# A change to a kernel

A Trainium2 kernel in Tile. Each change is traced through the code before it is run; then its result is given, and at the end why.

## The kernel

This version passes the check below.

~~~python
import math
from contextlib import ExitStack
import concourse.bass as bass
import concourse.tile as tile
from concourse import mybir
from concourse.masks import make_identity
from concourse._compat import with_exitstack
F32 = mybir.dt.float32
AF = mybir.ActivationFunctionType
ALU = mybir.AluOpType
AX = mybir.AxisListType
PSUM = bass.MemoryType.PSUM
P = 128
D = 512
NT = 256
T = NT // P
DC = D // P
H = 16
HD = D // H
Q = H // 4
JC = 512
SUB = JC // P
NPRE = 9
LN_EPS = 1e-5
SCALE = 1.0 / math.sqrt(HD)
HB = D // 2
(R_L0X_B, R_L0A_BV, R_L0A_BO, R_L1X_BV, R_L1X_BO, R_L1A_BV, R_L1A_BO, R_LN_G, R_LN_B) = range(9)
C_L0A_BQ, C_L0A_BK, C_L1X_BQ, C_L1X_BK, C_L1A_BQ, C_L1A_BK = range(6)
NCOLS = 6
@with_exitstack
def perceiver_kernel(
    ctx: ExitStack,
    tc: tile.TileContext,
    x_d, ctx_d, rows_d, cols_d, gate_rows_d,
    l0x_w_d, l0a_wqkv_d, l0a_wo_d, l0g_w_d, l0e_d,
    l1x_w_d, l1a_wqkv_d, l1a_wo_d, l1g_w_d, l1e_d, l1b1_d, l1b2_d,
    out_d,
):
    nc = tc.nc
    NCH = ctx_d.shape[0]
    NE0 = l0e_d.shape[0] - 1
    I0 = 384
    IC0 = I0 // P
    NE1, NHF = l1e_d.shape[0], l1e_d.shape[1]
    FH = l1b1_d.shape[2] // NHF * P
    FC = FH // P
    const = ctx.enter_context(tc.tile_pool(name="const", bufs=1))
    work = ctx.enter_context(tc.tile_pool(name="work", bufs=2))
    small = ctx.enter_context(tc.tile_pool(name="small", bufs=4))
    psum = ctx.enter_context(tc.tile_pool(name="psum", bufs=2, space=PSUM))
    ring = [f"b{k}" for k in range(6)]
    def take(what, shape=None):
        home = ring.pop(0)
        return psum.tile(shape or [P, 512], F32, tag=home, name=f"ps_{what}", bufs=1), home
    def give(home):
        ring.append(home)
    def ps_mm(shape=None):
        tile, home = take("mm", shape)
        give(home)
        return tile
    ps_sc = ps_mm
    def ps_ac(shape=None):
        return psum.tile(shape or [P, 512], F32, tag="ac", name="ps_ac", bufs=2)
    ctx_scope = ExitStack()
    kvp = ctx_scope.enter_context(tc.tile_pool(name="kvp", bufs=3, side="right"))
    dram = ctx_scope.enter_context(
        tc.tile_pool(name="dram", bufs=1, space=bass.MemoryType.DRAM)
    )
    early_scope = ExitStack()
    early = early_scope.enter_context(tc.tile_pool(name="early", bufs=2, side="right"))
    l0_scope = ExitStack()
    l0 = l0_scope.enter_context(tc.tile_pool(name="l0", bufs=1))
    x = const.tile([P, T, D], F32, name="x")
    nc.sync.dma_start(out=x, in_=x_d.rearrange("(t p) d -> p t d", p=P))
    rows = {}
    def load_rows(pool, first, last):
        part = pool.tile([P, last + 1 - first, D], F32, name=f"rows{first}")
        nc.gpsimd.dma_start(out=part, in_=rows_d[first : last + 1].partition_broadcast(P))
        for k in range(first, last + 1):
            rows[k] = part[:, k - first, :]
    load_rows(kvp, R_L1X_BV, R_L1X_BO)
    grow = const.tile([P, NE0 + NE1], F32, name="grow")
    nc.gpsimd.dma_start(out=grow, in_=gate_rows_d.partition_broadcast(P))
    cols = const.tile([P, NCOLS, DC], F32, name="cols")
    nc.gpsimd.dma_start(out=cols, in_=cols_d)
    l0g_w = const.tile([P, DC, NE0], F32, name="l0g_w")
    nc.gpsimd.dma_start(out=l0g_w, in_=l0g_w_d)
    l1g_w = const.tile([P, DC, NE1], F32, name="l1g_w")
    nc.gpsimd.dma_start(out=l1g_w, in_=l1g_w_d)
    l1b1 = const.tile([P, NE1, NHF * FC], F32, name="l1b1")
    nc.gpsimd.dma_start(out=l1b1, in_=l1b1_d)
    ident = const.tile([P, P], F32, name="ident")
    make_identity(nc, ident)
    eps = const.tile([P, 1], F32, name="eps")
    nc.vector.memset(eps, LN_EPS)
    tri = const.tile([P, NE0, NE0], F32, name="tri")
    nc.gpsimd.memset(tri, 1.0)
    nc.gpsimd.affine_select(
        out=tri, in_=tri, compare_op=ALU.is_ge, fill=0.0, base=-1,
        pattern=[[1, NE0], [-1, NE0]], channel_multiplier=0,
    )
    band = const.tile([P, 2 * P], F32, name="band")
    nc.gpsimd.memset(band, 0.0)
    nc.gpsimd.affine_select(
        out=band, in_=band, compare_op=ALU.is_ge, fill=-1e30, base=-1,
        pattern=[[1, 2 * P]], channel_multiplier=-1,
    )
    nc.gpsimd.affine_select(
        out=band, in_=band, compare_op=ALU.is_ge, fill=-1e30, base=P,
        pattern=[[-1, 2 * P]], channel_multiplier=1,
    )
    halves = const.tile([P, P], F32, name="halves")
    nc.gpsimd.memset(halves, 0.0)
    nc.gpsimd.memset(halves[0:64, 64:128], -9e15)
    nc.gpsimd.memset(halves[64:128, 0:64], -9e15)
    class InOrder:
        def __lshift__(self, ins):
            tc.keep_in_program_order(ins)
    queue = InOrder()
    def norm_stats(src):
        st = small.tile([P, 6], F32, tag="bn_st", name="bn_st")
        nc.vector.bn_stats(out=st, in_=src)
        mv = small.tile([P, 2], F32, tag="bn_mv", name="bn_mv")
        nc.vector.bn_aggr(out=mv, in_=st)
        sd = small.tile([P, 1], F32, tag="bn_sd", name="bn_sd")
        nc.scalar.activation(sd, mv[:, 1:2], AF.Sqrt, bias=eps)
        rs = small.tile([P, 1], F32, tag="bn_rs", name="bn_rs")
        nc.vector.reciprocal(rs, sd)
        return mv[:, 0:1], rs
    def norm_T(roll=0, fill=None):
        xT = work.tile([P, DC, NT], F32, tag="xT", name="xT", bufs=1)
        for t in range(T):
            mean, rs = norm_stats(x[:, t, :])
            xn = work.tile([P, D], F32, tag="xn", name="xn")
            nc.vector.tensor_scalar(xn, x[:, t, :], mean, rs, ALU.subtract, ALU.mult)
            if t == 0 and fill:
                fill(2)
            tp = ps_mm([P, DC, P])
            for dc in range(DC):
                queue << nc.tensor.transpose(tp[:, dc, :], xn[:, dc * P : (dc + 1) * P], ident)
            at = (t * P - roll) % NT
            first = min(P, NT - at)
            nc.vector.tensor_copy(xT[:, :, at : at + first], tp[:, :, :first])
            if first < P:
                nc.vector.tensor_copy(xT[:, :, : P - first], tp[:, :, first:])
        return xT
    def add_rows(t, ps, row):
        tmp = work.tile([P, D], F32, tag="tmp", name="tmp")
        nc.vector.tensor_add(tmp, ps, rows[row])
        nc.vector.tensor_add(x[:, t, :], x[:, t, :], tmp)
    def feature_major(res, w, f0, xT, col, scale=None):
        for fc in range(DC):
            ps = ps_mm([P, NT])
            for dc in range(DC):
                queue << nc.tensor.matmul(
                    ps, w[:, dc, f0 + fc * P : f0 + (fc + 1) * P], xT[:, dc, :],
                    start=dc == 0, stop=dc == DC - 1,
                )
            b = cols[:, col, fc : fc + 1]
            if scale is None:
                nc.vector.tensor_scalar(res[:, fc, :], ps, b, None, ALU.add)
            else:
                nc.vector.tensor_scalar(res[:, fc, :], ps, b, scale, ALU.add, ALU.mult)
    def project_out(oT, w, row):
        for t in range(T):
            ps = ps_mm()
            for dc in range(DC):
                queue << nc.tensor.matmul(
                    ps, oT[:, dc, t * P : (t + 1) * P], w[:, dc, :],
                    start=dc == 0, stop=dc == DC - 1,
                )
            add_rows(t, ps, row)
    def self_attention(xT, wo, col_q, row_v, row_o, blocks, load_qkv, roll=0, fill=None):
        fill = fill or (lambda n: None)
        with tc.tile_pool(name="sa", bufs=1) as sa:
            v = sa.tile([P, T, D], F32, name="v_sa")
            oT = sa.tile([P, DC, NT], F32, name="oT")
            qT = sa.tile([P, DC, NT], F32, name="qT_sa")
            kT = sa.tile([P, DC, NT], F32, name="kT_sa")
            with tc.tile_pool(name="saw", bufs=1) as saw:
                wqkv = load_qkv(saw)
                xT = xT()
                feature_major(qT, wqkv, 0, xT, col_q)
                feature_major(kT, wqkv, D, xT, col_q + 1)
                for t in range(T):
                    ps = ps_mm()
                    for dc in range(DC):
                        queue << nc.tensor.matmul(
                            ps, xT[:, dc, t * P : (t + 1) * P], wqkv[:, dc, 2 * D : 3 * D],
                            start=dc == 0, stop=dc == DC - 1,
                        )
                    nc.vector.tensor_add(v[:, t, :], ps, rows[row_v])
            with tc.tile_pool(name="sas", bufs=2) as sas:
                attention_blocks(sas, qT, kT, v, oT, blocks, roll, fill)
            fill(1)
            project_out(oT, wo, row_o)
    def attention_blocks(sas, qT, kT, v, oT, blocks, roll, fill):
        def weights(t, qp):
            keys, mask = blocks[t]
            k0, nk = keys[0] * P, len(keys) * P
            mask_b = mask.unsqueeze(1).to_broadcast([P, 2, nk])
            sc = [ps_sc([P, 2, 256]) for _ in range(4)]
            for i in range(2):
                for r in range(4):
                    part = slice(32 * r, 32 * r + 32)
                    queue << nc.tensor.matmul(
                        sc[r][:, i, :nk],
                        qT[part, 2 * qp + i, t * P : (t + 1) * P],
                        kT[part, 2 * qp + i, k0 : k0 + nk],
                        start=True, stop=True,
                    )
            e = sas.tile([P, 4, 2, nk], F32, tag="e_sa", name="e_sa", padded_shape=[P, 4, 2, 256])
            nm = small.tile([P, 4, 2], F32, tag="nm_sa", name="nm_sa")
            sm = small.tile([P, 4, 2], F32, tag="sm_sa", name="sm_sa")
            for r in range(4):
                s = sas.tile([P, 2, nk], F32, tag="s_sa", name="s_sa", padded_shape=[P, 2, 256])
                nc.vector.scalar_tensor_tensor(
                    s, sc[r][:, :, :nk], SCALE, mask_b, ALU.mult, ALU.add
                )
                nc.vector.tensor_reduce(nm[:, r, :], s, AX.X, ALU.max, negate=True)
                for i in range(2):
                    nc.scalar.activation(
                        e[:, r, i, :], s[:, i, :], AF.Exp, bias=nm[:, r, i : i + 1],
                        accum_out=sm[:, r, i : i + 1],
                    )
            rc = small.tile([P, 4, 2], F32, tag="rc_sa", name="rc_sa")
            nc.vector.reciprocal(rc, sm)
            for r in range(4):
                nc.vector.tensor_mul(
                    e[:, r], e[:, r], rc[:, r].unsqueeze(2).to_broadcast([P, 2, nk])
                )
            return e
        def attend(t, qp, e):
            keys, _ = blocks[t]
            pT = sas.tile([P, 4, 2, 2, P], F32, tag="pT", name="pT", bufs=1)
            for r in range(4):
                tp = ps_ac([P, 2, 2, P])
                for i in range(2):
                    for kb in range(len(keys)):
                        queue << nc.tensor.transpose(tp[:, i, kb, :], e[:, r, i, kb * P : (kb + 1) * P], ident)
                nc.any.tensor_copy(pT[:, r, :, : len(keys), :], tp[:, :, : len(keys), :])
            av = ps_mm([P, 2, P])
            for i in range(2):
                for kb, kt in enumerate(keys):
                    for r in range(4):
                        h = 4 * (2 * qp + i) + r
                        queue << nc.tensor.matmul(
                            av[32 * r : 32 * r + 32, i, :],
                            v[:, kt, h * HD : (h + 1) * HD],
                            pT[:, r, i, kb, :],
                            start=kb == 0 and i == 0, stop=kb == len(keys) - 1,
                            skip_group_check=True,
                        )
            at = (t * P + roll) % NT
            first = min(P, NT - at)
            q2 = slice(2 * qp, 2 * qp + 2)
            nc.vector.tensor_copy(oT[:, q2, at : at + first], av[:, :, :first])
            if first < P:
                nc.vector.tensor_copy(oT[:, q2, : P - first], av[:, :, first:])
        pending = None
        for t in range(T):
            for qp in range(Q // 2):
                e = weights(t, qp)
                fill(2 if pending is None else 1)
                if pending is not None:
                    attend(*pending)
                pending = (t, qp, e)
        fill(1)
        attend(*pending)
    def top_k_mask(vals, n, k):
        other = vals.unsqueeze(1).to_broadcast([P, n, n])
        own = vals.unsqueeze(2).to_broadcast([P, n, n])
        gt = work.tile([P, n, n], F32, tag="tk_gt", name="tk_gt")
        nc.vector.tensor_tensor(gt, other, own, ALU.is_gt)
        eq = work.tile([P, n, n], F32, tag="tk_eq", name="tk_eq")
        nc.vector.tensor_tensor(eq, other, own, ALU.is_equal)
        nc.vector.tensor_mul(eq, eq, tri[:, :n, :n])
        nc.vector.tensor_add(gt, gt, eq)
        rank = small.tile([P, n], F32, tag="tk_rank", name="tk_rank")
        nc.vector.tensor_reduce(rank, gt, AX.X, ALU.add)
        mask = small.tile([P, n], F32, tag="tk_mask", name="tk_mask")
        nc.vector.tensor_scalar(mask, rank, float(k), None, ALU.is_lt)
        return mask
    def gate_logits(xT, t, w, n):
        ps = ps_mm([P, n])
        for dc in range(DC):
            queue << nc.tensor.matmul(
                ps, xT[:, dc, t * P : (t + 1) * P], w[:, dc, :],
                start=dc == 0, stop=dc == DC - 1,
            )
        return ps
    def quarter(t, i, j):
        return t[:, 2 * i : 2 * i + 2, HB * j : HB * (j + 1)]
    wq7 = kvp.tile([P, 2, 7, 2, HB], F32, name="wq7", bufs=1)
    W_A11, W_A12, W_A22, W_S1, W_S2, W_S3, W_S4 = range(7)
    def load_weights(k, matrix):
        for j, part in ((0, W_A11), (1, W_A12)):
            nc.sync.dma_start(out=wq7[:, k, part], in_=l1x_w_d[:, matrix, 2 * j : 2 * j + 2, :HB])
        a21 = early.tile([P, 2, HB], F32, tag="a21", name="a21")
        nc.sync.dma_start(out=a21, in_=l1x_w_d[:, matrix, 0:2, HB:])
        nc.sync.dma_start(out=wq7[:, k, W_A22], in_=l1x_w_d[:, matrix, 2:4, HB:])
        w = wq7[:, k]
        nc.vector.tensor_add(w[:, W_S1], a21, w[:, W_A22])
        nc.vector.tensor_sub(w[:, W_S2], w[:, W_S1], w[:, W_A11])
        nc.vector.tensor_sub(w[:, W_S3], w[:, W_A11], a21)
        nc.vector.tensor_sub(w[:, W_S4], w[:, W_A12], w[:, W_S2])
    def key_bias(i):
        return cols[:, C_L1X_BK, 2 * i : 2 * i + 2].unsqueeze(2).to_broadcast([P, 2, HB])
    def value_bias(i):
        return rows[R_L1X_BV][:, HB * i : HB * (i + 1)].unsqueeze(1).to_broadcast([P, 2, HB])
    dbk = kvp.tile([P, 2], F32, name="dbk", bufs=1)
    nc.vector.tensor_sub(dbk, cols[:, C_L1X_BK, 2:4], cols[:, C_L1X_BK, 0:2])
    dbv = kvp.tile([P, HB], F32, name="dbv", bufs=1)
    nc.vector.tensor_sub(dbv, rows[R_L1X_BV][:, HB:], rows[R_L1X_BV][:, :HB])
    def chunk_sums(ct):
        ts = kvp.tile([P, 4, 2, HB], F32, tag="ts", name="ts", bufs=2)
        def steps():
            b11, b12, b21, b22 = (quarter(ct, i, j) for i in range(2) for j in range(2))
            for k, (a, b) in enumerate(((b12, b11), (b22, ts[:, 0]), (b22, b12), (ts[:, 1], b21))):
                queue << nc.gpsimd.tensor_sub(ts[:, k], a, b)
                yield
        return ts, steps()
    def seven(ct, ts, out, is_key):
        w = wq7[:, 0 if is_key else 1]
        def times(a, b):
            ps, home = take("kv", [P, 2, HB])
            fixed, moving = (w[:, a], b) if is_key else (b, w[:, a])
            for m in range(2):
                for d in range(2):
                    queue << nc.tensor.matmul(
                        ps[:, m, :], fixed[:, d, m * P : (m + 1) * P], moving[:, d, :],
                        start=d == 0, stop=d == 1,
                    )
            return ps, home
        def c(i, j):
            return quarter(out, i, j) if is_key else quarter(out, j, i)
        bias, more = (key_bias(0), dbk.unsqueeze(2)) if is_key else (value_bias(0), dbv.unsqueeze(1))
        c11, c12, c21, c22 = c(0, 0), c(0, 1), c(1, 0), c(1, 1)
        for a, b, uses in (
            (W_A11, quarter(ct, 0, 0), ((c11, bias),)),
            (W_S2, ts[:, 1], ((c12, c11),)),
            (W_A12, quarter(ct, 1, 0), ((c11, c11),)),
            (W_S3, ts[:, 2], ((c21, c21),)),
            (W_S1, ts[:, 0], ((c22, c21), (c12, c12))),
            (W_S4, quarter(ct, 1, 1), ((c12, c12),)),
            (W_A22, ts[:, 3], ((c21, c21),)),
        ):
            ps, home = times(a, b)
            for to, old in uses:
                queue << nc.vector.tensor_tensor(
                    to, old, ps, ALU.subtract if a == W_A22 else ALU.add
                )
            if a == W_S2:
                queue << nc.gpsimd.tensor_add(c21, c12, more.to_broadcast([P, 2, HB]))
            give(home)
            yield
    csum = const.tile([P, DC, NCH], F32, name="csum")
    kv_d = [dram.tile([2, P, DC * JC], F32, name=f"kv{c}") for c in range(NPRE)]
    summed = set()
    def chunk_sum(c, ct):
        if c in summed:
            return
        summed.add(c)
        if c % 3 == 0:
            nc.vector.tensor_reduce(csum[:, :, c], ct, AX.X, ALU.add)
        else:
            for dc in range(DC):
                junk = early.tile([P, JC], F32, tag="junk", name="junk")
                nc.scalar.activation(junk, ct[:, dc, :], AF.Identity, accum_out=csum[:, dc, c : c + 1])
    def load_sum(c):
        ct = kvp.tile([P, DC, JC], F32, tag="ct", name="ct")
        nc.sync.dma_start(out=ct, in_=ctx_d[c])
        chunk_sum(c, ct)
    def early_load(c):
        if c < FIRST:
            ct = early.tile([P, DC, JC], F32, tag="ck", name="ck")
        else:
            ct = kvp.tile([P, DC, JC], F32, tag="ct", name="ct")
        nc.sync.dma_start(out=ct, in_=ctx_d[c])
        chunk_sum(c, ct)
        ts, steps = chunk_sums(ct)
        for _ in steps:
            pass
        return ct, ts
    def early_chunk(c, ct, ts):
        kT = kvp.tile([P, DC, JC], F32, tag="kT", name="kT", bufs=2)
        yield from seven(ct, ts, kT, True)
        nc.gpsimd.dma_start(out=kv_d[c][0], in_=kT.rearrange("p c j -> p (c j)"))
        v = kvp.tile([P, SUB, D], F32, tag="v", name="v", bufs=2)
        yield from seven(ct, ts, v, False)
        nc.gpsimd.dma_start(out=kv_d[c][1], in_=v.rearrange("p s d -> p (s d)"))
    FIRST = 7
    load_weights(0, 1)
    first = [early_load(0)]
    load_weights(1, 2)
    load_rows(l0, R_L0X_B, R_L0A_BO)
    first.append(early_load(1))
    rest = list(range(FIRST, NCH))
    for c in range(FIRST):
        units = early_chunk(c, *first[c])
        n = min(8, len(rest)) if c + 1 < FIRST else len(rest)
        for k in range(14):
            for c2 in rest[n * k // 14 : n * (k + 1) // 14]:
                load_sum(c2)
            next(units, 0)
        for _ in units:
            pass
        rest = rest[n:]
        if c + 2 < FIRST:
            first.append(early_load(c + 2))
    early_scope.close()
    def early_rest():
        for c in range(FIRST, NPRE):
            yield from early_chunk(c, *early_load(c))
    unmade = early_rest()
    def early_fill(n):
        for _ in range(2 * n):
            next(unmade, 0)
    l0a_scope = ExitStack()
    l0w = l0a_scope.enter_context(tc.tile_pool(name="l0w", bufs=1))
    l0a_wo = l0w.tile([P, DC, D], F32, name="l0a_wo")
    with tc.tile_pool(name="l0xw", bufs=1) as l0xw:
        l0x_w = l0xw.tile([P, 2 * DC, D], F32, name="l0x_w")
        nc.sync.dma_start(out=l0x_w, in_=l0x_w_d)
        nc.sync.dma_start(out=l0a_wo, in_=l0a_wo_d)
        cmean = const.tile([P, DC], F32, name="cmean")
        nc.vector.tensor_reduce(cmean, csum, AX.X, ALU.add)
        nc.vector.tensor_scalar(cmean, cmean, 1.0 / (NCH * JC), None, ALU.mult)
        cmean_b = l0xw.tile([P, DC, P], F32, name="cmean_b")
        nc.vector.tensor_copy(cmean_b, cmean.unsqueeze(2).to_broadcast([P, DC, P]))
        xT = norm_T()
        pss = [ps_mm() for _ in range(T)]
        for k in range(2 * DC):
            for t in range(T):
                lhsT = xT[:, k, t * P : (t + 1) * P] if k < DC else cmean_b[:, k - DC, :]
                queue << nc.tensor.matmul(pss[t], lhsT, l0x_w[:, k, :], start=k == 0, stop=k == 2 * DC - 1)
        for t in range(T):
            add_rows(t, pss[t], R_L0X_B)
    def l0a_qkv(pool):
        w = pool.tile([P, DC, 3 * D], F32, name="l0a_wqkv")
        nc.sync.dma_start(out=w, in_=l0a_wqkv_d)
        return w
    self_attention(
        lambda: norm_T(fill=early_fill), l0a_wo, C_L0A_BQ, R_L0A_BV, R_L0A_BO,
        [([0], band[:, P:]), ([0, 1], band)], l0a_qkv, fill=early_fill,
    )
    l0a_scope.close()
    l0_scope.close()
    moe_scope = ExitStack()
    moe0 = moe_scope.enter_context(tc.tile_pool(name="moe0", bufs=2))
    xT = norm_T(fill=early_fill)
    early_fill(NPRE * 7)
    comb = []
    for t in range(T):
        ps = gate_logits(xT, t, l0g_w, NE0)
        score = small.tile([P, NE0], F32, tag="score", name="score")
        nc.scalar.activation(score, ps, AF.Sigmoid)
        sb = small.tile([P, NE0], F32, tag="sb", name="sb")
        nc.vector.tensor_add(sb, score, grow[:, :NE0])
        g = sb.rearrange("p (g e) -> p g e", g=4)
        pair = small.tile([P, 4, 6], F32, tag="pair", name="pair")
        nc.vector.tensor_add(pair[:, :, 0:3], g[:, :, 0:3], g[:, :, 1:4])
        nc.vector.tensor_add(pair[:, :, 3:5], g[:, :, 0:2], g[:, :, 2:4])
        nc.vector.tensor_add(pair[:, :, 5:6], g[:, :, 0:1], g[:, :, 3:4])
        gs = small.tile([P, 4], F32, tag="gs", name="gs")
        nc.vector.tensor_reduce(gs, pair, AX.X, ALU.max)
        gm = top_k_mask(gs, 4, 2)
        low = small.tile([P, 4], F32, tag="low", name="low")
        nc.vector.tensor_scalar(low, gm, 1.0, 1e30, ALU.subtract, ALU.mult)
        m = small.tile([P, NE0], F32, tag="msk", name="msk")
        m3 = m.rearrange("p (g e) -> p g e", g=4)
        nc.vector.tensor_mul(m3, g, gm.unsqueeze(2).to_broadcast([P, 4, 4]))
        nc.vector.tensor_add(m3, m3, low.unsqueeze(2).to_broadcast([P, 4, 4]))
        sel = top_k_mask(m, NE0, 4)
        w = small.tile([P, NE0], F32, tag="w0", name="w0")
        nc.vector.tensor_mul(w, score, sel)
        den = small.tile([P, 1], F32, tag="den", name="den")
        nc.vector.tensor_reduce(den, w, AX.X, ALU.add)
        nc.vector.tensor_scalar(den, den, 1e-20, None, ALU.add)
        nc.vector.reciprocal(den, den)
        cb = const.tile([P, NE0], F32, name=f"comb{t}")
        nc.vector.tensor_scalar(cb, w, den, 2.5, ALU.mult, ALU.mult)
        comb.append(cb)
    def moe0_out(e, hT, wt):
        w2 = wt[:, 2 * DC * I0 :].rearrange("p (i h) -> p i h", h=D)
        for t in range(T):
            ps = ps_ac()
            for ic in range(IC0):
                queue << nc.tensor.matmul(
                    ps, hT[:, ic, t * P : (t + 1) * P], w2[:, ic, :],
                    start=ic == 0, stop=ic == IC0 - 1,
                )
            if e < NE0:
                nc.vector.scalar_tensor_tensor(
                    x[:, t, :], ps, comb[t][:, e : e + 1], x[:, t, :], ALU.mult, ALU.add
                )
            else:
                nc.vector.tensor_add(x[:, t, :], x[:, t, :], ps)
    pending = None
    for e in range(NE0 + 1):
        wt = moe0.tile([P, 2 * DC * I0 + IC0 * D], F32, tag="we0", name="we0", bufs=3)
        nc.sync.dma_start(out=wt, in_=l0e_d[e])
        w1 = wt[:, : DC * I0].rearrange("p (c i) -> p c i", c=DC)
        w3 = wt[:, DC * I0 : 2 * DC * I0].rearrange("p (c i) -> p c i", c=DC)
        hT = moe0.tile([P, IC0, NT], F32, tag="hT0", name="hT0")
        for ic in range(IC0):
            gu = ps_sc([P, 2, NT])
            for k, wk in enumerate((w1, w3)):
                for dc in range(DC):
                    queue << nc.tensor.matmul(
                        gu[:, k, :], wk[:, dc, ic * P : (ic + 1) * P], xT[:, dc, :],
                        start=dc == 0, stop=dc == DC - 1,
                    )
            sg = moe0.tile([P, NT], F32, tag="sg", name="sg")
            nc.scalar.activation(sg, gu[:, 0, :], AF.Silu)
            nc.vector.tensor_mul(hT[:, ic, :], sg, gu[:, 1, :])
        if pending is not None:
            moe0_out(*pending)
        pending = (e, hT, wt)
    moe0_out(*pending)
    moe_scope.close()
    with tc.tile_pool(name="xa", bufs=2) as xa:
        e_like = xa.tile([P, H // 2, NT], F32, tag="e", name="wq", bufs=4)
        wq = e_like.rearrange("p a b -> p (a b)").rearrange("p (c d) -> p c d", c=DC)
        nc.sync.dma_start(out=wq, in_=l1x_w_d[:, 0])
        late = list(range(NPRE, NCH))
        sequence, n = [], 0
        for k in range(NCH):
            if n * NCH <= k * NPRE and n < NPRE:
                sequence.append(n)
                n += 1
            else:
                sequence.append(late[k - n])
        cts, kTs, vs_of = {}, {}, {}
        homes = {("kT", k): None for k in range(2)} | {("kTp", 0): None}
        def key_tile(c):
            home = next(h for h in homes if homes[h] is None)
            homes[home] = c
            if home[0] == "kT":
                kTs[c] = kvp.tile([P, DC, JC], F32, tag="kT", name="kT", bufs=2)
            else:
                kTs[c] = xa.tile([P, DC, JC], F32, tag="kTp", name="kTp", bufs=1)
        def finished(c):
            homes[next(h for h in homes if homes[h] == c)] = None
        made = set()
        def load(k):
            if k < len(late):
                cts[k] = kvp.tile([P, DC, JC], F32, tag="ct", name="ct")
                nc.sync.dma_start(out=cts[k], in_=ctx_d[late[k]])
        def projections():
            load(0)
            load(1)
            ts, steps = chunk_sums(cts[0])
            for _ in steps:
                pass
            for k, c in enumerate(late):
                if k == 0:
                    key_tile(c)
                    for n, step in enumerate(seven(cts[k], ts, kTs[c], True)):
                        if n == 6:
                            made.add(("k", c))
                        yield step
                load(k + 2)
                if k + 1 < len(late):
                    next_ts, steps = chunk_sums(cts[k + 1])
                v = kvp.tile([P, SUB, D], F32, tag="v", name="v", bufs=2)
                for s in range(SUB):
                    vs_of[c, s] = v[:, s, :]
                for n, step in enumerate(seven(cts[k], ts, v, False)):
                    next(steps, 0)
                    if n == 6:
                        made.add(("v", c))
                    yield step
                if k + 1 < len(late):
                    ts, c = next_ts, late[k + 1]
                    key_tile(c)
                    for n, step in enumerate(seven(cts[k + 1], ts, kTs[c], True)):
                        if n == 6:
                            made.add(("k", c))
                        yield step
        stream = projections()
        total, done = 14 * len(late), 0
        def fill(upto):
            nonlocal done
            while done < upto and next(stream, 0) is None:
                done += 1
        fill(7)
        qT = xa.tile([P, DC, NT], F32, name="qT", bufs=1)
        feature_major(qT, wq, 0, norm_T(), C_L1X_BQ, SCALE)
        acc = [ps_ac([P, 2, NT]) for _ in range(2)]
        def restore(c):
            key_tile(c)
            nc.sync.dma_start(out=kTs[c].rearrange("p c j -> p (c j)"), in_=kv_d[c][0])
            vp = xa.tile([P, SUB, D], F32, tag="vp", name="vp", bufs=1)
            nc.sync.dma_start(out=vp.rearrange("p s d -> p (s d)"), in_=kv_d[c][1])
            for s in range(SUB):
                vs_of[c, s] = vp[:, s, :]
        def scores(c, s, qp, e, nm, sm, first):
            sc, homes_of = zip(*(take("sc", [P, 2, NT]) for _ in range(4)))
            for i in range(2):
                for r in range(4):
                    part = slice(32 * r, 32 * r + 32)
                    queue << nc.tensor.matmul(
                        sc[r][:, i, :],
                        kTs[c][part, 2 * qp + i, s * P : (s + 1) * P],
                        qT[part, 2 * qp + i, :],
                        start=True, stop=True,
                    )
            first()
            for r in range(4):
                queue << nc.vector.tensor_reduce(
                    nm[:, 2 * qp : 2 * qp + 2, r], sc[r], AX.X, ALU.max, negate=True
                )
                for i in range(2):
                    q = 2 * qp + i
                    queue << nc.scalar.activation(
                        e[:, 4 * i + r, :], sc[r][:, i, :], AF.Exp,
                        bias=nm[:, q, r : r + 1], accum_out=sm[:, q, r : r + 1],
                    )
                if r < 2:
                    give(homes_of[r])
            return homes_of[2:]
        def attend(first, last, qp, es, v):
            for i in range(2):
                for r in range(4):
                    h = 4 * (2 * qp + i) + r
                    queue << nc.tensor.matmul(
                        acc[qp][32 * r : 32 * r + 32, i, :],
                        v[:, h * HD : (h + 1) * HD], es[qp][:, 4 * i + r, :],
                        start=first and i == 0, stop=last, skip_group_check=True,
                    )
        def inverse(sm):
            rc = small.tile([P, H], F32, tag="rc", name="rc")
            queue << nc.vector.reciprocal(rc, sm.rearrange("p q r -> p (q r)"))
            return rc
        def scaled(c, s, rc):
            vs = xa.tile([P, D], F32, tag="vs", name="vs", bufs=3)
            queue << nc.gpsimd.tensor_mul(
                vs.rearrange("p (h d) -> p h d", h=H),
                vs_of[c, s].rearrange("p (h d) -> p h d", h=H),
                rc.unsqueeze(2).to_broadcast([P, H, HD]),
            )
            return vs
        halves_of = NCH * SUB * 2
        due = [(0, done), (halves_of, total)]
        for at, c in enumerate(sequence):
            if c >= NPRE:
                k = 14 * (c - NPRE)
                due += [(2 * SUB * at, k + 7), (2 * SUB * at + 2, k + 14)]
        plan, at = [done], due[0]
        while at[0] < halves_of:
            slope, to = max(((d[1] - at[1]) / (d[0] - at[0]), d) for d in due if d[0] > at[0])
            plan += [math.ceil(at[1] + slope * k) for k in range(1, to[0] - at[0] + 1)]
            at = to
        pending, n = None, 0
        restore(sequence[0])
        for c, following in zip(sequence, [*sequence[1:], None]):
            for s in range(SUB):
                if s == SUB - 1 and following is not None and following < NPRE:
                    restore(following)
                assert c < NPRE or ("k", c) in made
                nm = small.tile([P, Q, 4], F32, tag="nm", name="nm")
                sm = small.tile([P, Q, 4], F32, tag="sm", name="sm")
                es = []
                for qp in range(2):
                    e = xa.tile([P, H // 2, NT], F32, tag="e", name="e", bufs=4)
                    es.append(e)
                    def first():
                        if qp == 0 and pending is not None:
                            pc, ps, psm = pending[2]
                            pending[1][1] = scaled(pc, ps, inverse(psm))
                    last = scores(c, s, qp, e, nm, sm, first)
                    n += 1
                    fill(min(plan[n], done + 1))
                    give(last[0])
                    fill(plan[n])
                    give(last[1])
                    assert qp == 0 or c < NPRE or ("v", c) in made
                    if pending is not None:
                        attend(*pending[0], qp, *pending[1])
                pending = ((n == 2, n == halves_of), [es, None], [c, s, sm])
            finished(c)
        pc, ps, psm = pending[2]
        pending[1][1] = scaled(pc, ps, inverse(psm))
        for qp in range(2):
            attend(*pending[0], qp, *pending[1])
        wo = kvp.tile([P, DC, JC], F32, tag="ct", name="wo")
        nc.sync.dma_start(out=wo, in_=l1x_w_d[:, 3])
        oT = xa.tile([P, DC, NT], F32, tag="oT", name="oT", bufs=1)
        for qp in range(2):
            queue << nc.vector.tensor_copy(oT[:, 2 * qp : 2 * qp + 2, :], acc[qp])
        project_out(oT, wo, R_L1X_BO)
    ctx_scope.close()
    late_pool = ctx.enter_context(tc.tile_pool(name="late", bufs=1))
    load_rows(late_pool, R_L1A_BV, R_LN_B)
    l1b2 = late_pool.tile([NE1, D], F32, name="l1b2")
    nc.gpsimd.dma_start(out=l1b2, in_=l1b2_d)
    ffn_scope = ExitStack()
    ffn = ffn_scope.enter_context(tc.tile_pool(name="ffn", bufs=2, side="right"))
    with tc.tile_pool(name="l1a", bufs=1) as l1a:
        l1a_wo = l1a.tile([P, DC, D], F32, name="l1a_wo")
        nc.sync.dma_start(out=l1a_wo, in_=l1a_wo_d)
        def l1a_qkv(pool):
            w = pool.tile([P, DC, 3 * D], F32, name="l1a_wqkv")
            nc.sync.dma_start(out=w, in_=l1a_wqkv_d)
            return w
        self_attention(
            lambda: norm_T(roll=64), l1a_wo, C_L1A_BQ, R_L1A_BV, R_L1A_BO,
            [([0], halves), ([1], halves)], l1a_qkv, roll=64,
        )
    xT = norm_T()
    probs = []
    y = late_pool.tile([P, T, D], F32, name="y")
    for t in range(T):
        ps = gate_logits(xT, t, l1g_w, NE1)
        lg = small.tile([P, NE1], F32, tag="lg", name="lg")
        nc.vector.tensor_add(lg, ps, grow[:, NE0:])
        nc.vector.tensor_scalar(lg, lg, 1.0 / 0.9, None, ALU.mult)
        keep = top_k_mask(lg, NE1, 2)
        nm = small.tile([P, 1], F32, tag="nm1", name="nm1")
        nc.vector.tensor_reduce(nm, lg, AX.X, ALU.max, negate=True)
        ex = small.tile([P, NE1], F32, tag="ex", name="ex")
        nc.scalar.activation(ex, lg, AF.Exp, bias=nm)
        nc.vector.tensor_mul(ex, ex, keep)
        sm = small.tile([P, 1], F32, tag="sm1", name="sm1")
        nc.vector.tensor_reduce(sm, ex, AX.X, ALU.add)
        nc.vector.reciprocal(sm, sm)
        pr = const.tile([P, NE1], F32, name=f"probs{t}")
        nc.vector.tensor_scalar(pr, ex, sm, None, ALU.mult)
        probs.append(pr)
        tp = ps_mm([NE1, P])
        queue << nc.tensor.transpose(tp, pr, ident)
        prT = small.tile([NE1, P], F32, tag="prT", name="prT")
        nc.vector.tensor_copy(prT, tp)
        ps = ps_mm()
        queue << nc.tensor.matmul(ps, prT, l1b2, start=True, stop=True)
        nc.vector.tensor_copy(y[:, t, :], ps)
    def ffn_out(e, hT, wt):
        w2 = wt[:, DC * FH :].rearrange("p (f h) -> p f h", h=D)
        for t in range(T):
            ps = ps_ac()
            for fc in range(FC):
                queue << nc.tensor.matmul(
                    ps, hT[:, fc, t * P : (t + 1) * P], w2[:, fc, :],
                    start=fc == 0, stop=fc == FC - 1,
                )
            nc.vector.scalar_tensor_tensor(
                y[:, t, :], ps, probs[t][:, e : e + 1], y[:, t, :], ALU.mult, ALU.add
            )
    pending = None
    for e in range(NE1):
        for hf in range(NHF):
            wt = ffn.tile([P, DC * FH + FC * D], F32, tag="we1", name="we1", bufs=4)
            nc.sync.dma_start(out=wt, in_=l1e_d[e, hf])
            w1 = wt[:, : DC * FH].rearrange("p (c f) -> p c f", c=DC)
            hT = ffn.tile([P, FC, NT], F32, tag="hT1", name="hT1")
            for fc in range(FC):
                ps = ps_sc([P, NT])
                for dc in range(DC):
                    queue << nc.tensor.matmul(
                        ps, w1[:, dc, fc * P : (fc + 1) * P], xT[:, dc, :],
                        start=dc == 0, stop=dc == DC - 1,
                    )
                b = hf * FC + fc
                nc.scalar.activation(hT[:, fc, :], ps, AF.Gelu, bias=l1b1[:, e, b : b + 1])
            if pending is not None:
                ffn_out(*pending)
            pending = (e, hT, wt)
    ffn_out(*pending)
    ffn_scope.close()
    out_v = out_d.rearrange("(t p) d -> p t d", p=P)
    for t in range(T):
        mean, rs = norm_stats(y[:, t, :])
        yn = work.tile([P, D], F32, tag="xn", name="yn")
        nc.vector.tensor_scalar(yn, y[:, t, :], mean, rs, ALU.subtract, ALU.mult)
        nc.vector.tensor_mul(yn, yn, rows[R_LN_G])
        add_rows(t, yn, R_LN_B)
        nc.sync.dma_start(out=out_v[:, t, :], in_=x[:, t, :])
def _by_partition(w):
    k, n = w.shape
    return w.reshape(k // P, P, n).transpose(1, 0, 2)
def _layout(i):
    import numpy as np
    a = {}
    a["x"] = i["x"].reshape(NT, D)
    a["ctx"] = i["ctx_1024"].reshape(-1, JC, DC, P).transpose(0, 3, 2, 1)
    wqkv1 = i["L1_attn_w_qkv"].reshape(D, H, 3, HD).transpose(0, 2, 1, 3).reshape(D, 3 * D)
    bqkv1 = i["L1_attn_b_qkv"].reshape(H, 3, HD).transpose(1, 0, 2).reshape(3 * D)
    bqkv0 = i["L0_attn_bqkv"]
    a["rows"] = np.stack([
        i["L0_xattn_b"], bqkv0[2 * D :], i["L0_attn_bo"], i["L1_xattn_bv"], i["L1_xattn_bo"],
        bqkv1[2 * D :], i["L1_attn_b_o"], i["L1_ffn_ln_g"], i["L1_ffn_ln_b"],
    ])
    a["cols"] = np.stack([
        bqkv0[:D], bqkv0[D : 2 * D], i["L1_xattn_bq"], i["L1_xattn_bk"], bqkv1[:D], bqkv1[D : 2 * D],
    ]).reshape(NCOLS, DC, P).transpose(2, 0, 1)
    a["gate_rows"] = np.concatenate([i["L0_ffn_gate_bias"], i["L1_ffn_gate_b"]])
    a["l0x_w"] = _by_partition(i["L0_xattn_W"].T)
    a["l0a_wqkv"] = _by_partition(i["L0_attn_Wqkv"].T)
    a["l0a_wo"] = _by_partition(i["L0_attn_Wo"].T)
    a["l0g_w"] = _by_partition(i["L0_ffn_gate_w"].T)
    def packed(parts):
        return np.concatenate([_by_partition(w).reshape(P, -1) for w in parts], axis=1)
    experts = list(zip(i["L0_ffn_w1"], i["L0_ffn_w3"], i["L0_ffn_w2"]))
    experts.append((i["L0_ffn_ws1"], i["L0_ffn_ws3"], i["L0_ffn_ws2"]))
    a["l0e"] = np.stack([packed([w.T for w in e]) for e in experts])
    a["l1x_w"] = np.stack([_by_partition(i[f"L1_xattn_{w}"]) for w in ("Wq", "Wk", "Wv", "Wo")], axis=1)
    a["l1a_wqkv"] = _by_partition(wqkv1)
    a["l1a_wo"] = _by_partition(i["L1_attn_w_o"])
    a["l1g_w"] = _by_partition(i["L1_ffn_gate_w"])
    w1, w2 = i["L1_ffn_w1"], i["L1_ffn_w2"]
    fh = 512
    a["l1e"] = np.stack([
        np.stack([
            packed([w1[e][:, f : f + fh], w2[e][f : f + fh]]) for f in range(0, w1.shape[2], fh)
        ])
        for e in range(w1.shape[0])
    ])
    ne, f = i["L1_ffn_b1"].shape
    a["l1b1"] = i["L1_ffn_b1"].reshape(ne, f // P, P).transpose(2, 0, 1)
    a["l1b2"] = i["L1_ffn_b2"]
    return {k: np.ascontiguousarray(v) for k, v in a.items()}
def kernel(**inputs):
    import numpy as _np
    import concourse.bacc as _bacc
    import concourse.tile as _tile
    from concourse import mybir as _mybir
    from concourse.bass_utils import run_bass_kernel_spmd as _run
    nc = _bacc.Bacc("TRN2", target_bir_lowering=False, num_devices=1)
    arrays, args = {}, []
    for name, a in _layout({k: _np.asarray(v) for k, v in inputs.items()}).items():
        arrays[f"in_{name}_dram"] = a
        args.append(nc.dram_tensor(f"in_{name}_dram", a.shape, _mybir.dt.from_np(a.dtype), kind="ExternalInput").ap())
    args.append(nc.dram_tensor("out_0_dram", (NT, D), F32, kind="ExternalOutput").ap())
    with _tile.TileContext(nc) as tc:
        perceiver_kernel(tc, *args)
    r = _run(nc, [arrays], core_ids=[0])
    return r.results[0]["out_0_dram"].reshape(1, NT, D)
~~~

## The check

Each version is built for the chip and then run in the instruction-level simulator with its race detector on. The run must end, and the outputs must be finite and agree with the reference within bounds. A version can fail by a data race, a semaphore race, a deadlock, NaN or inf, wrong values, a read of memory that it has not written, or a refusal by the build. The simulator fills memory that was never written with NaN and refuses most reads of bytes that still belong to an earlier tile. Tile gives a tile its slot at its first write; tiles of one tag take their slots in the order in which the code first writes them, while other ready work may be reordered; a deadlock over slots is found when the kernel is built.

## Change 1, to the kernel above

~~~diff
--- before.py
+++ after.py
@@ -384,11 +384,21 @@
         return ct, ts
     def early_chunk(c, ct, ts):
         kT = kvp.tile([P, DC, JC], F32, tag="kT", name="kT", bufs=2)
-        yield from seven(ct, ts, kT, True)
-        nc.gpsimd.dma_start(out=kv_d[c][0], in_=kT.rearrange("p c j -> p (c j)"))
-        v = kvp.tile([P, SUB, D], F32, tag="v", name="v", bufs=2)
-        yield from seven(ct, ts, v, False)
-        nc.gpsimd.dma_start(out=kv_d[c][1], in_=v.rearrange("p s d -> p (s d)"))
+        for part in range(2):
+            if part == 0:
+                out = kvp.tile([P, DC, JC], F32, tag="kT", name="kT", bufs=2)
+            else:
+                out = kvp.tile([P, SUB, D], F32, tag="v", name="v", bufs=2)
+            for n, step in enumerate(seven(ct, ts, out, part == 0)):
+                if n == 3:
+                    store()
+                yield step
+            unstored.append((kv_d[c][part], out.rearrange("p a b -> p (a b)")))
+    unstored = []
+    def store():
+        for to, out in unstored:
+            queue << nc.gpsimd.dma_start(out=to, in_=out)
+        unstored.clear()
     FIRST = 7
     load_weights(0, 1)
     first = [early_load(0)]
@@ -450,6 +460,7 @@
     moe0 = moe_scope.enter_context(tc.tile_pool(name="moe0", bufs=2))
     xT = norm_T(fill=early_fill)
     early_fill(NPRE * 7)
+    store()
     comb = []
     for t in range(T):
         ps = gate_logits(xT, t, l0g_w, NE0)
@@ -579,14 +590,18 @@
                             made.add(("k", c))
                         yield step
         stream = projections()
-        total, done = 14 * len(late), 0
+        groups, done = (1, 2, 1, 2, 1), 0
+        total = 2 * len(groups) * len(late)
         def fill(upto):
             nonlocal done
-            while done < upto and next(stream, 0) is None:
+            while done < min(upto, total):
+                for _ in range(groups[done % len(groups)]):
+                    next(stream)
                 done += 1
-        fill(7)
+        fill(5)
         qT = xa.tile([P, DC, NT], F32, name="qT", bufs=1)
-        feature_major(qT, wq, 0, norm_T(), C_L1X_BQ, SCALE)
+        feature_major(qT, wq, 0, norm_T(fill=lambda n: fill(10)), C_L1X_BQ, SCALE)
+        fill(11)
         acc = [ps_ac([P, 2, NT]) for _ in range(2)]
         def restore(c):
             key_tile(c)
@@ -595,7 +610,7 @@
             nc.sync.dma_start(out=vp.rearrange("p s d -> p (s d)"), in_=kv_d[c][1])
             for s in range(SUB):
                 vs_of[c, s] = vp[:, s, :]
-        def scores(c, s, qp, e, nm, sm, first):
+        def scores(c, s, qp, e, nm, sm, first, between):
             sc, homes_of = zip(*(take("sc", [P, 2, NT]) for _ in range(4)))
             for i in range(2):
                 for r in range(4):
@@ -608,6 +623,8 @@
                     )
             first()
             for r in range(4):
+                if r == 3:
+                    between()
                 queue << nc.vector.tensor_reduce(
                     nm[:, 2 * qp : 2 * qp + 2, r], sc[r], AX.X, ALU.max, negate=True
                 )
@@ -645,8 +662,8 @@
         due = [(0, done), (halves_of, total)]
         for at, c in enumerate(sequence):
             if c >= NPRE:
-                k = 14 * (c - NPRE)
-                due += [(2 * SUB * at, k + 7), (2 * SUB * at + 2, k + 14)]
+                k = 2 * len(groups) * (c - NPRE)
+                due += [(2 * SUB * at, k + len(groups)), (2 * SUB * at + 2, k + 2 * len(groups))]
         plan, at = [done], due[0]
         while at[0] < halves_of:
             slope, to = max(((d[1] - at[1]) / (d[0] - at[0]), d) for d in due if d[0] > at[0])
@@ -669,7 +686,10 @@
                         if qp == 0 and pending is not None:
                             pc, ps, psm = pending[2]
                             pending[1][1] = scaled(pc, ps, inverse(psm))
-                    last = scores(c, s, qp, e, nm, sm, first)
+                    def between():
+                        if done < plan[n + 1] and groups[done % len(groups)] == 1:
+                            fill(done + 1)
+                    last = scores(c, s, qp, e, nm, sm, first, between)
                     n += 1
                     fill(min(plan[n], done + 1))
                     give(last[0])
~~~

### Trace

1. Diff in order.
- `early_chunk`: one loop over two parts, tags `kT` and `v` (2 slots each). The first `kT = kvp.tile(...)` stays, unused. Stores move to `store()`, kept in order on the Pool queue.
- A `store()` after `early_fill(NPRE * 7)`.
- `fill`: units of `groups = (1, 2, 1, 2, 1)` and a new `total`. `fill(5)`, then `fill(10)` inside `norm_T`, then `fill(11)`.
- `scores`: calls `between()` before r == 3.
- `due`: rescaled to 10 units a chunk.
- `between`: may run one unit of size 1.

2. Does the leftover `kT` take a slot? Nothing writes that object, because `seven` receives `out`. A tile gets its slot at its first write, so none is taken.

3. Are the deferred stores complete and timely? Chunk 0's keys are appended after their seven groups and stored after group 3 of chunk 0's values. Chunk 0's values are stored after group 3 of chunk 1's keys. Chunk 2's keys, the third `kT`, come later than the store of chunk 0's keys, and values behave alike. Chunk 6's values are stored inside chunk 7, and `out` lives in `kvp`, which `early_scope.close()` leaves open. After chunk 8, 126 `next` calls exhaust 28 yields, so the last append happens and the added `store()` writes `kv_d[8][1]` before any `restore`. Destination and source are the same [P, 2048] as before. This closes.

4. Does the stream count match? The groups sum to 7, so 10 units are 14 yields. `projections` yields 7 + 7L + 7(L-1) = 14L, and `total` is 10L. The bare `next(stream)` never meets the end.

5. PSUM ring. `scores` takes four of six homes. At r == 3 homes 0 and 1 have been given back, so four are in `ring`. A size-1 unit takes one and gives it after its adds. `sc[2]` and `sc[3]` are not in `ring` until `give(last[...])`. In `norm_T` the fill runs before `tp = ps_mm(...)`, so no live tile is overtaken. The ring closes.

6. Names in `between`: `n` and `done` are locals of the kernel function, and `plan[n + 1]` reaches at most index `halves_of`, which exists. It never exceeds the plan of its own iteration.

7. Unit numbering for late chunk j: keys are units 10j+1 to 10j+5, values 10j+6 to 10j+10. The start moved from old 7 of 14 (half a chunk) to 11 of 10 (more than one chunk). Which tiles does this lead press on: `homes` for keys, and the two `v` slots?

8. NCH is not printed: `ctx_d.shape[0]` comes from input shapes left out. The load pattern gives a hint: up to 8 sums in each of six chunks, the remainder in the seventh, suits about 64 chunks (57 = 48 + 9). Take 64 first, then 32.

9. Plan for 64. Restored chunks sit at positions 0, 8, 15, 22 and so on; `late` has 55 and `total` is 550. From (0, 11) the steepest due point lies near the end: position 63 is late[54], giving (506, 550), slope 539/506 = 1.065; position 56 gives 479/450 = 1.064; position 7 only 59/58. So plan[8] = ceil(19.5) = 20, plan[9] = 21, plan[13] = ceil(24.8) = 25, plan[14] = ceil(25.9) = 26.

10. Key homes. During chunk 0: late[0] in kT, late[1] in kT (unit 11), chunk 0 in kTp. Late[2] needs a home at unit 21, n = 9, and `finished(0)` ran after n = 8. One is free, so this holds. Late[3] at unit 31 comes at n = 18 or 19, after chunk 9 finished at n = 16. At n = 62 the keys of late[6], late[7] and the restored chunk make three; late[8] (unit 81) waits until n = 65 or 66. Keys fit, narrowly.

11. Value slots. Tag `v` has `bufs=2`. Late[0] (chunk 9) and late[1] hold both. Late[2]'s first write is unit 26, the first group of `seven(cts[k], ts, v, False)`. By step 9 that is in iteration n = 14. Chunk 9 is position 1, iterations 9 to 16. Who last reads its values? `scaled(pc, ps, inverse(psm))` is called from `first()` one subchunk late: s = 2 at iteration 15 and s = 3 at iteration 17. So late[2]'s value write is issued before two reads of the tile whose slot it needs.

12. Can reordering rescue it? The write is `queue << nc.vector.tensor_tensor(...)`. The read is a Pool `tensor_mul` needing `queue << nc.vector.reciprocal`, also kept in order and later on the Vector queue. The write waits for the slot, the slot for the `tensor_mul`, the `tensor_mul` for the reciprocal, and the reciprocal sits behind the write. That is a cycle.

13. Old plan for contrast: slope (98-7)/58 = 1.569, late[2]'s values start at old unit 36, and 28/1.569 = 17.8 gives n = 18. That is after iteration 17, so the slot was free. The new lead removes that margin.

14. With NCH = 32: restores at 0, 4, 8, 11, 15, 18, 22, 25, 29; steepest point (226, 210), slope 199/226 = 0.8805. plan[15] = ceil(24.21) = 25, plan[16] = ceil(25.09) = 26. Unit 26 falls in iteration 16, still before the read in 17, so the same cycle. At 16 chunks the slope is near 0.5 and unit 26 would come well after 17, with no cycle.

15. Weighing. Stores, ring, names, stream length and key homes close. The value slot does not: for 32 or 64 chunks the third late `v` is first written before chunk 9's last scaled read, with the write and that read's reciprocal on an ordered Vector queue. The schedule decides this at build, before any value is computed. The unprinted NCH is the main doubt. The forecast is a slot deadlock found when the kernel is built.

Verdict before the run: it deadlocks (chance of passing: 23 in 100).

### Result

The version deadlocked.

~~~text
DeadlockException: Deadlock detected!
Tile ct_4126 (needed by I-4127, InstDMACopy from kernel.py::560) is waiting for a slot of tag 'ct' (without tag= or offset=, a tile's tag is its name) of pool 'kvp' (bufs=3); all of that tag's slots are held by ct_2950, ct_3212, ct_3669.
Tile vp_6990 (needed by I-6991, InstDMACopy from kernel.py::610) is waiting for a slot of tag 'vp' (without tag= or offset=, a tile's tag is its name) of pool 'xa' (bufs=1); all of that tag's slots are held by vp_5158.
Tile v_3672 (needed by I-3678, InstTensorTensor from kernel.py::350) is waiting for a slot of tag 'v' (without tag= or offset=, a tile's tag is its name) of pool 'kvp' (bufs=2); all of that tag's slots are held by v_2953, v_3215.
Tile ps_sc_3697 (needed by I-3701, InstMatmult from kernel.py::618) is waiting for a slot of tag 'b3' of pool 'psum' (bufs=1); all of that tag's slots are held by ps_kv_3673.
If the tiles on a line above must be live at the same time, raise bufs= for their tag or give some of them another tag.
  line 855, in kernel: with _tile.TileContext(nc) as tc:
~~~

## Trying a fix

Steps 11 and 12 name it: `v_3672` is the third late value tile, `v_2953` and `v_3215` hold both slots, and I-3678 at line 350 blocks the Vector queue. `plan` needs an upper bound tied to the values' last scaled reads.

~~~diff
--- before.py
+++ after.py
@@ -671,4 +671,8 @@
             at = to
         pending, n = None, 0
+        for at, c in enumerate(sequence):
+            if c >= NPRE:
+                limit = len(groups) * (2 * (c - NPRE) + 5)
+                plan = [min(u, limit) if m <= 2 * SUB * (at + 1) else u for m, u in enumerate(plan)]
         restore(sequence[0])
         for c, following in zip(sequence, [*sequence[1:], None]):
~~~

Late chunk j, at position p, gets its last `scaled` read in iteration 8p + 9. Until 8p + 8 the plan now stops at unit 10j + 25, one before the first write of chunk j + 2's values. Every due count stays below that limit, and key homes are only taken later. The new risk is a burst of about five units once a limit lifts, each with its own ring home; a hidden race or second slot cycle remains possible. Chance of passing: 88 in 100.

The patched version passed the check.

The run confirms that the limit on `plan` removes the cycle and that no second fault shows in the check; the patched version was not run on a chip. The patch cures the fault for the check, keeping `fill(10)` and `fill(11)`. It gives up some lead wherever the limit binds. Mending the starting lead at `fill(10)` and `fill(11)` would be another place. The forecast's "about five units" suits the trace's guess of 64 chunks; the likely count of about 48 gives four at iteration 17.

## Why change 1 failed

The rule comes from the code and Tile's slot rule: with `bufs=2`, a value tile's first write must be queued after the last `scaled` read of the tile two before it, because `queue` keeps the Vector writes and the reciprocals in program order. Before the change, the stream started at 7 of 14 steps. For 48 chunks that put the third late values' first group in iteration 19, after the read in 17.

On a chip. The build stops while the instructions are being ordered, so no program exists and nothing reaches a chip.

The trace in hindsight. Step 11, with step 12, decided it. Steps 8 and 9 rested on a guess that NCH is about 64. The numbers in the message fit about 48 instead: `ct_3669` to `ct_4126` is 457, likely 97 for one late chunk of the stream plus ten iterations of 36, and `vp_5158` to `vp_6990` is 1832, likely 40 iterations, 40 units and one restore.

With 48 the steepest point is (298, 310) and the slope 299/298, not 539/506. Still plan[13] = 25 and plan[14] = 26, so the write falls in iteration 14, as step 11 said; step 14's iteration 16 is the figure for 32 chunks.

The deadlock and the pass of the patched version settle the doubt over the `v` slot. Steps 3, 5 and 10, on stores, ring and key homes, are consistent with that pass.

To carry over. When a change shifts the lead of a producer that is interleaved by a plan, compute the iteration of each rotating tile's next first write and compare it with the last deferred read of the slot's old tile, on queues kept in program order.
